# A change to a kernel

A Trainium2 kernel in raw Bass. Each change is traced through the code before it is run; then its result is given, and at the end why.

## The inputs

From the reference program:

~~~python
kernel_name = 'mk_adaln_ffn_d2_seqx_r8_5d6784'
~~~

The reference program's inputs, by name, type and shape:

~~~text
x: float32 [128, 32, 512]
cond_128: float32 [128, 128]
fside_S_0: float32 [32]
L0_cond_W0: float32 [128, 128]
L0_cond_b0: float32 [128]
L0_cond_W1: float32 [128, 128]
L0_cond_b1: float32 [128]
L0_cond_W2: float32 [128, 8]
L0_cond_b2: float32 [8]
L0_cond_weight: float32 [8, 32, 32, 1]
L0_cond_bias_k: float32 [8, 32]
L0_ffn_W_up: float32 [512, 512]
L0_ffn_gate_w: float32 [4, 512]
L0_ffn_expert_bias: float32 [4]
L0_ffn_lora_A: float32 [4, 8, 512]
L0_ffn_lora_B: float32 [4, 512, 8]
L1_cond_weight: float32 [32, 8, 9]
L1_cond_c_weight: float32 [32, 128]
L1_ffn_W_base: float32 [512, 512]
L1_ffn_b_base: float32 [512]
L1_ffn_W_gate: float32 [8, 512]
L1_ffn_A: float32 [8, 16, 512]
L1_ffn_B: float32 [8, 512, 16]
~~~

## The kernel

This version passes the check below. Parts that the changes do not touch are left out, as marked.

~~~python
from contextlib import ExitStack
import concourse.bass as bass
from concourse import mybir
ALU = mybir.AluOpType
ACT = mybir.ActivationFunctionType
AX_X = mybir.AxisListType.X
F32 = mybir.dt.float32
F32R = mybir.dt.float32r
U32 = mybir.dt.uint32
P = 128
B = 128
C = 32
H = 512
SPT = P // C
NT = B // SPT
NQ = 4
NM = H // NQ
KC = H // P
E0, R0 = 4, 8
Z0 = E0 * R0
E1, R1 = 8, 16
KATT = 8
TAPS = 9
GROUPS = 4
GC = C // GROUPS
SLOTS = TAPS + NQ - 1
PAD = NM + 2
HALF = H // 2
L0W = H + Z0 + E0
L1W = HALF + P + E1
XQ = 16 * SPT
EARLY = 4 * P
REST = 3
LOWEST = -3.4028234663852886e38
def adaln_ffn(nc, x, cond, fside, W0, b0, W1, b1, W2, b2, wmix, bias_k, w_up, gate_w,
# ... lines 36 to 38 left out
    rows_dram = nc.dram_tensor("agg_rows", [B * C], F32, kind="Internal").ap()
    with ExitStack() as ctx:
        def sb(name, shape, dt=F32):
            return ctx.enter_context(nc.sbuf_tensor(name, shape, dt))
        def sem(name):
            return ctx.enter_context(nc.semaphore(name))
        def bank(name, banks=1):
            return ctx.enter_context(nc.psum_tensor(name, [P, banks, 512], F32))
        ps_mix, ps_conv, ps_turn, ps_ct = (bank(n) for n in ("ps_mix", "ps_conv", "ps_turn", "ps_ct"))
        ps_up, ps_base = bank("ps_up", 2), bank("ps_base", 2)
# ... lines 49 to 62 left out
        iota8, iota_e = sb("iota8", [P, E1]), sb("iota_e", [P, E0, R0])
# ... lines 64 to 83 left out
        lane_rep = sb("lane_rep", [P, SPT, C])
        lb_rep = sb("lb_rep", [P, NQ, 3, E0, R0])
        b1m_t = sb("b1m_t", [P, NQ, E1, R1])
        xt = sb("xt", [P, 2, H])
        prod, gsum = sb("prod", [P, C, KATT]), sb("gsum", [P, C])
        mix_w = sb("mix_w", [P, SPT, C])
        y32, y_hi, y_lo = sb("y32", [P, KC, P]), sb("y_hi", [P, KC, P], F32R), sb("y_lo", [P, KC, P], F32R)
        gl0, m80, ix0 = sb("gl0", [P, 8]), sb("m80", [P, 8]), sb("ix0", [P, 8], U32)
        ixf0, zm, zc = sb("ixf0", [P, 1]), sb("zm", [P, E0, R0]), sb("zc", [P, 3, Z0], F32R)
        zT = sb("zT", [3 * Z0, P], F32R)
        x1p = sb("x1p", [P, NQ, NM])
        x1b = sb("x1b", [P, 2, H])
        xq = sb("xq", [P, SPT, PAD])
        xq_hi, xq_lo = sb("xq_hi", [P, SPT, PAD], F32R), sb("xq_lo", [P, SPT, PAD], F32R)
        c32, c_hi, c_lo = sb("c32", [P, SPT, NM]), sb("c_hi", [P, NQ, P], F32R), sb("c_lo", [P, NQ, P], F32R)
        m81, ix1, ixf1 = sb("m81", [P, 8]), sb("ix1", [P, 8], U32), sb("ixf1", [P, 2])
        d2, e2, esum, erec = sb("d2", [P, 2]), sb("e2", [P, 2]), sb("esum", [P, 1]), sb("erec", [P, 1])
        r0, r1, route = sb("r0", [P, E1]), sb("r1", [P, E1]), sb("route", [P, E1])
        hw = sb("hw", [P, E1, R1])
        hT_hi, hT_lo = sb("hT_hi", [P, P], F32R), sb("hT_lo", [P, P], F32R)
        ot = sb("ot", [P, 2, H])
        in_cond, in_mlp = sem("in_cond"), [sem(f"in_mlp{n}") for n in range(3)]
        in_mix, in_bias, in_ctx, in_conv = sem("in_mix"), sem("in_bias"), sem("in_ctx"), sem("in_conv")
        in_rows, in_b1 = sem("in_rows"), sem("in_b1")
# ... lines 108 to 111 left out
        xq_in, stored = sem("xq_in"), [sem("stored0"), sem("stored1")]
        ident_zero, ident_ready, consts_ready = sem("ident_zero"), sem("ident_ready"), sem("consts_ready")
        wctx_turned, wctx_copied, table_loaded = sem("wctx_turned"), sem("wctx_copied"), sem("table_loaded")
        masks_ready, taps_zero, taps_ready = sem("masks_ready"), sem("taps_zero"), sem("taps_ready")
# ... lines 116 to 125 left out
        wmix_copied, lane_copied, lb_copied, b1_copied = (sem("wmix_copied"), sem("lane_copied"),
                                                          sem("lb_copied"), sem("b1_copied"))
        fill_done, fill_hi, fill_lo = sem("fill_done"), sem("fill_hi"), sem("fill_lo")
        prod_done, gsum_done, mixw_done = sem("prod_done"), sem("gsum_done"), sem("mixw_done")
        mix_done, y32_done, yhi_done, ylo_done = sem("mix_done"), sem("y32_done"), sem("yhi_done"), sem("ylo_done")
        up_done, gate0_step, z_ready, zt_done, zT_ready = (sem("up_done"), sem("gate0_step"), sem("z_ready"),
                                                           sem("zt_done"), sem("zT_ready"))
        upgate_done, basegate_done = sem("upgate_done"), sem("basegate_done")
        lb_done, x1_done, x1b_done = sem("lb_done"), sem("x1_done"), sem("x1b_done")
        xqhi_done, xqlo_done, ct_done = sem("xqhi_done"), sem("xqlo_done"), sem("ct_done")
        conv_done, c32_done, chi_done, clo_done = sem("conv_done"), sem("c32_done"), sem("chi_done"), sem("clo_done")
        base_done, gate1_step, d2_ready, e2_ready, hw_done = (sem("base_done"), sem("gate1_step"), sem("d2_ready"),
                                                              sem("e2_ready"), sem("hw_done"))
        ht_done, hthi_done, htlo_done = sem("ht_done"), sem("hthi_done"), sem("htlo_done")
        delta_done, out_done = sem("delta_done"), sem("out_done")
        fills = []
        for q in range(NQ):
            cols = slice(q * NM, (q + 1) * NM)
            fills.append(((in_up[q * 2 // NQ], 16), [wup_raw[:, q, k * P:(k + 1) * P] for k in range(KC)], KC, NM,
                          up_hi[:, :, cols], up_lo[:, :, cols]))
        ga = [ga_raw[:, k * P:(k + 1) * P] for k in range(KC)]
        fills.append(((in_small0, 48), ga, KC, Z0 + E0, up_hi[:, :, H:L0W], up_lo[:, :, H:L0W]))
        LB_FILL = len(fills)
        fills.append(((lb_copied, 1), [lb_rep[:, q].rearrange("m a e r -> m (a e r)")
                                        for q in range(NQ)], NQ, NM, None, None))
        fills.append(((in_gate, 16), [g1_raw[:, q:H:NQ] for q in range(NQ)], NQ, E1,
                      base_hi[:, :, 0, HALF + P:L1W], base_lo[:, :, 0, HALF + P:L1W]))
# ... lines 153 to 160 left out
        NF = len(fills)
        NF0 = LB_FILL + 1
        NF1, NF2 = NF0 + 1, NF0 + 1 + NQ
# ... lines 164 to 170 left out
        def fill_bank(n, parts=P):
            _, _, cnt, width, hi, _ = fills[n]
            v = bank_of[n][0:parts, 0:cnt * width].rearrange("p (k d) -> p k d", k=cnt)
            if hi is not None and len(hi.shape) == 4:
                v = v.rearrange("p (j k) d -> p j k d", j=2)
            return v
        def once(tile):
            return not isinstance(tile, int) or 0 <= tile < NT
        def after(eng, sem, count):
            if not isinstance(count, int) or count > 0:
                eng.wait_ge(sem, count)
        FIRST, LAST = 4, NT - 2
        STEPS = NT + 2
        def iterate(eng, body):
            for i in range(FIRST):
                body(i, i % 2)
            with eng.Fori(FIRST // 2, LAST // 2) as pair:
                body(pair * 2, 0)
                body(pair * 2 + 1, 1)
            for i in range(LAST, STEPS):
                body(i, i % 2)
        def pair_count(i, par, off):
            return (i + (off - (par + off) % 2)) * 8 + 16
        def position_major(c):
            return c[:].rearrange("m p (b o) -> m b p o", b=SPT)
        block = ctx.enter_context(nc.Block())
        @block.sync
        def _(sp):
            def load_x(t, par):
                sp.dma_start(xt[:, par], x_rows[bass.ds(t * P, P), :]).then_inc(x_in[par], 16)
            def load_base(half):
                k2 = slice(half * KC // 2, (half + 1) * KC // 2)
                sp.dma_start(wbase_raw[:, k2], w_base.rearrange("(k p) h -> p k h", p=P)[:, k2])\
                    .then_inc(in_base, 16)
            sp.dma_start(cond_s[:], cond).then_inc(in_cond, 16)
            sp.dma_start(W0_s[:], W0).then_inc(in_mlp[0], 16)
            sp.dma_start(b0_s[:], b0.rearrange("(p a) -> p a", a=1)).then_inc(in_mlp[0], 16)
            sp.dma_start(W1_s[:], W1).then_inc(in_mlp[1], 16)
            sp.dma_start(b1_s[:], b1.rearrange("(p a) -> p a", a=1)).then_inc(in_mlp[1], 16)
            sp.dma_start(W2_s[:], W2).then_inc(in_mlp[2], 16)
            sp.dma_start(b2_s[:], b2.partition_broadcast(P)).then_inc(in_mlp[2], 16)
            sp.dma_start(biask_s[:], bias_k).then_inc(in_bias, 16)
            sp.dma_start(wmix_s[:], wmix.rearrange("k o i a -> o k (i a)")).then_inc(in_mix, 16)
            for half in range(2):
                q2 = slice(half * NQ // 2, (half + 1) * NQ // 2)
                sp.dma_start(wup_raw[:, q2], w_up.rearrange("(m q) h -> m q h", q=NQ)[:, q2])\
                    .then_inc(in_up[half], 16)
                if half == 0:
                    load_x(0, 0)
            sp.dma_start(wctx_s[:], wctx).then_inc(in_ctx, 16)
            load_base(0)
            sp.wait_ge(aggb_ready, 1)
            sp.dma_start(rows_dram.rearrange("(b o) -> b o", b=B), agg_b[:]).then_inc(rows_out, 16)
            load_base(1)
            sp.wait_ge(rows_out, 16)
            sp.dma_start(rows[:, 0:EARLY], rows_dram[0:EARLY].partition_broadcast(P)).then_inc(rows_in[0], 16)
            load_x(1, 1)
            sp.dma_start(g1_raw[:], w_gate).then_inc(in_gate, 16)
            sp.dma_start(ebias_s[:], ebias.partition_broadcast(P)).then_inc(in_rows, 16)
            for q in range(NQ):
                sp.dma_start(fside_s[q * C:(q + 1) * C], fside.rearrange("(o a) -> o a", a=1))\
                    .then_inc(in_fside, 16)
            sp.dma_start(a1_raw[:], a1.rearrange("e r d -> (e r) d")).then_inc(in_a1, 16)
            sp.dma_start(bbase_s[:], b_base.partition_broadcast(P)).then_inc(in_rows, 16)
            def body(i, par):
                if once(i):
                    sp.wait_ge(x1_done, i + 1)
                    after(sp, xqlo_done, i)
                    for b in range(SPT):
                        sp.dma_start(xq[:, b, 1:1 + NM], x1p[b * C:(b + 1) * C]).then_inc(xq_in, 16)
                    if not isinstance(i, int) or i + 2 < NT:
                        load_x(i + 2, par)
                if isinstance(i, int) and i < REST:
                    part = (B * C - EARLY) // REST
                    cols = slice(EARLY + i * part, B * C if i == REST - 1 else EARLY + (i + 1) * part)
                    sp.dma_start(rows[:, cols], rows_dram[cols].partition_broadcast(P)).then_inc(rows_in[1], 16)
                if once(i - 2):
                    sp.wait_ge(out_done, i - 1)
                    sp.dma_start(out_rows[bass.ds((i - 2) * P, P), :], ot[:, par]).then_inc(stored[par], 16)
            iterate(sp, body)
            for par in range(2):
                sp.wait_ge(stored[par], 16 * (NT // 2))
        @block.gpsimd
        def _(pool):
            pool.memset(ident[:], 0.0).then_inc(ident_zero, 1)
            pool.wait_ge(ident_zero, 1)
            pool.affine_select(out=ident[:], in_=ident[:], compare_op=ALU.not_equal, fill=1.0, base=0,
                               pattern=[[-1, P]], channel_multiplier=1).then_inc(ident_ready, 1)
            pool.dma_start(ga_raw[0:Z0], lora_a.rearrange("e r h -> (e r) h")).then_inc(in_small0, 16)
            pool.dma_start(ga_raw[Z0:Z0 + E0], gate_w).then_inc(in_small0, 16)
            pool.dma_start(lb_raw[:].rearrange("m e q r -> m e (q r)"),
                           lora_b.rearrange("e (m q) r -> m e (q r)", q=NQ)).then_inc(in_small0, 16)
            pool.dma_start(wconv_s[:], wconv.rearrange("o i k -> o (i k)")).then_inc(in_conv, 16)
            pool.iota(iota8[:], [[1, E1]], base=0, channel_multiplier=0,
                      allow_small_or_imprecise_dtypes=True).then_inc(consts_ready, 1)
            pool.iota(iota_e[:], [[1, E0], [0, R0]], base=0, channel_multiplier=0,
                      allow_small_or_imprecise_dtypes=True).then_inc(consts_ready, 1)
            pool.memset(xq[:], 0.0).then_inc(consts_ready, 1)
            def make_prod(t):
                after(pool, gsum_done, t)
                pool.tensor_tensor(prod[:], wmix_t[:], att_b[:, bass.ds(t, 1), :].to_broadcast([P, C, KATT]),
                                   ALU.mult).then_inc(prod_done, 1)
            pool.wait_ge(in_small0, 48)
            for n in range(3):
                cp = pool.tensor_copy(lb_rep[:, :, n], lb_raw[:].rearrange("m e q r -> m q e r"))
            cp.then_inc(lb_copied, 1)
            pool.wait_ge(attb_ready, 1)
            pool.wait_ge(wmix_ready, 1)
            make_prod(0)
            make_prod(1)
            pool.dma_start(b1m_raw[:].rearrange("m e q r -> m e (q r)"),
                           bb1.rearrange("e (m q) r -> m e (q r)", q=NQ)).then_inc(in_b1, 16)
            pool.wait_ge(y32_done, 1)
            pool.wait_ge(yhi_done, 1)
            pool.tensor_tensor(y_lo[:], y32[:], y_hi[:], ALU.subtract).then_inc(ylo_done, 1)
            pool.wait_ge(in_b1, 16)
            pool.tensor_copy(b1m_t[:], b1m_raw[:].rearrange("m e q r -> m q e r")).then_inc(b1_copied, 1)
            def body(i, par):
                if once(i - 1):
                    pool.wait_ge(xqhi_done, i)
                    pool.wait_ge(xq_in, i * XQ)
                    pool.tensor_tensor(xq_lo[:], xq[:], xq_hi[:], ALU.subtract).then_inc(xqlo_done, 1)
                if once(i + 2):
                    make_prod(i + 2)
                if once(i + 1):
                    pool.wait_ge(y32_done, i + 2)
                    pool.wait_ge(yhi_done, i + 2)
                    pool.tensor_tensor(y_lo[:], y32[:], y_hi[:], ALU.subtract).then_inc(ylo_done, 1)
                if isinstance(i, int) and i == 0:
                    pool.wait_ge(in_rows, 32)
                if once(i):
                    pool.wait_ge(x1_done, i + 1)
                    after(pool, out_done, i - 1)
                    pool.tensor_tensor(x1b[:, par].rearrange("p (m q) -> p m q", q=NQ),
                                       x1p[:].rearrange("p q m -> p m q"),
                                       bbase_s[:].rearrange("p (m q) -> p m q", q=NQ),
                                       ALU.add).then_inc(x1b_done, 1)
            iterate(pool, body)
        @block.scalar
        def _(act):
# ... lines 311 to 314 left out
            act.wait_ge(table_loaded, 1)
            act.activation(h1T[:], ps_mix[:, 0, 0:P], ACT.Gelu, bias=b0_s[:, 0:1]).then_inc(gelu_done, 1)
            act.wait_ge(in_mlp[1], 32)
            act.wait_ge(mlp_done, 2)
            act.activation(h2T[:], ps_mix[:, 0, 0:P], ACT.Gelu, bias=b1_s[:, 0:1]).then_inc(gelu_done, 1)
            act.activation(ex[:, 0:1], ident[:, 0:1], ACT.Exp).then_inc(table_loaded, 1)
            def high_part(n):
                act.wait_ge(fill_done, n + 1)
                if n == LB_FILL:
                    v = fill_bank(n, 3 * Z0)
                    act.activation(lb_w[0:2 * Z0].rearrange("p (k d) -> p k d", k=NQ), v[0:2 * Z0],
                                   ACT.Copy).then_inc(fill_hi, 1)
                    act.activation(lb_tmp[2 * Z0:].rearrange("p (k d) -> p k d", k=NQ), v[2 * Z0:],
                                   ACT.Copy).then_inc(fill_hi, 1)
                else:
                    act.activation(fills[n][4], fill_bank(n), ACT.Copy).then_inc(fill_hi, 1)
            def y_high(t):
                act.wait_ge(y32_done, t + 1)
                act.activation(y_hi[:], y32[:], ACT.Copy).then_inc(yhi_done, 1)
            act.wait_ge(att_step, 3)
            act.wait_ge(table_loaded, 2)
            act.activation(ex[:], lg[:], ACT.Exp, bias=negm[:, 0:1], accum_out=exsum[:, 0:1]).then_inc(exp_done, 1)
            act.wait_ge(taps_ready, 1)
            for q in range(NQ):
                act.activation(taps_q[:, :, :, q],
                               taps[:, :, :, q:q + SLOTS].rearrange("o g i s -> o s (g i)"), ACT.Copy)\
                    .then_inc(taps_ready, 1)
            for n in range(LB_FILL):
# ... lines 343 to 345 left out
            act.wait_ge(conv_turned, 1)
            act.activation(conv_hi[:], ps_mix[:, 0, 0:SLOTS * C].rearrange("p (s o) -> p s o", s=SLOTS),
                           ACT.Copy).then_inc(convhi_ready, 1)
            high_part(NF0)
            def body(i, par):
                if once(i - 2):
                    act.wait_ge(d2_ready, i - 1)
                    act.activation(e2[:], d2[:], ACT.Exp, accum_out=esum[:, 0:1]).then_inc(e2_ready, 1)
                if once(i - 1):
                    if isinstance(i, int) and i == 1:
                        act.wait_ge(consts_ready, 3)
                    act.wait_ge(xq_in, i * XQ)
                    after(act, conv_done, i - 1)
                    act.activation(xq_hi[:], xq[:], ACT.Copy).then_inc(xqhi_done, 1)
                if once(i - 2):
                    act.wait_ge(ht_done, i - 1)
                    act.activation(hT_hi[:], ps_turn[:, 0, 0:P], ACT.Copy).then_inc(hthi_done, 1)
                if isinstance(i, int) and i == 0:
                    high_part(NF1)
                    high_part(NF1 + 1)
                if once(i):
                    act.wait_ge(zt_done, i + 1)
                    act.activation(zT[:], ps_turn[0:3 * Z0, 0, 0:P], ACT.Copy).then_inc(zT_ready, 1)
                if isinstance(i, int) and i == 0:
                    for n in range(NF1 + 2, NF2):
                        high_part(n)
                if once(i - 1):
                    act.wait_ge(ct_done, i)
                    for half in range(2):
                        q2 = slice(half * NQ // 2, (half + 1) * NQ // 2)
                        act.activation(position_major(c_hi)[:, :, q2],
                                       ps_ct[:, 0].rearrange("m (b p o) -> m b p o", b=SPT, p=NQ)[:, :, q2],
                                       ACT.Copy).then_inc(chi_done, 1)
                if once(i + 1):
                    y_high(i + 1)
                if isinstance(i, int) and i == 0:
                    for n in range(NF2, NF):
                        high_part(n)
            iterate(act, body)
        @block.vector
        def _(dve):
# ... lines 387 to 396 left out
            dve.memset(taps[:], 0.0).then_inc(taps_zero, 1)
            def low_part(n):
                dve.wait_ge(fill_hi, n + 1 + (n >= LB_FILL))
                if n == LB_FILL:
                    dve.tensor_tensor(lb_w[2 * Z0:].rearrange("p (k d) -> p k d", k=NQ),
                                      fill_bank(n, 3 * Z0)[2 * Z0:],
                                      lb_tmp[2 * Z0:].rearrange("p (k d) -> p k d", k=NQ),
                                      ALU.subtract).then_inc(fill_lo, 1)
                else:
                    dve.tensor_tensor(fills[n][5], fill_bank(n), fills[n][4], ALU.subtract).then_inc(fill_lo, 1)
            def mix_sums(t):
                dve.wait_ge(prod_done, t + 1)
                dve.tensor_reduce(gsum[:], prod[:], AX_X, ALU.add).then_inc(gsum_done, 1)
            def mix_blocks(t, half):
                if half == 0:
                    dve.wait_ge(gsum_done, t + 1)
                    after(dve, mix_done, t)
                b2 = slice(half * SPT // 2, (half + 1) * SPT // 2)
                dve.tensor_tensor(mix_w[:, b2], gsum[:].unsqueeze(1).to_broadcast([P, SPT // 2, C]),
                                  quad[:, b2].unsqueeze(2).to_broadcast([P, SPT // 2, C]), ALU.mult)\
                    .then_inc(mixw_done, 1)
            def y_sum(t):
                if isinstance(t, int) and t == EARLY // P:
                    dve.wait_ge(rows_in[1], 16 * REST)
                dve.wait_ge(mix_done, t + 1)
                after(dve, ylo_done, t)
                dve.tensor_tensor(y32[:], ps_mix[:, 0].rearrange("p (k r) -> p k r", k=KC),
                                  rows[:, bass.ds(t * P, P)].unsqueeze(1).to_broadcast([P, KC, P]),
                                  ALU.add).then_inc(y32_done, 1)
            dve.wait_ge(cond_turned, 1)
            dve.tensor_copy(condT[:], ps_mix[:, 0, 0:P]).then_inc(cond_copied, 1)
# ... lines 428 to 430 left out
            dve.wait_ge(masks_ready, 5)
            dve.tensor_copy(lane_rep[:], lane4[:].unsqueeze(2).to_broadcast([P, SPT, C])).then_inc(lane_copied, 1)
            dve.wait_ge(in_mlp[2], 32)
            dve.wait_ge(mlp_done, 3)
            dve.tensor_tensor(lg[:], ps_mix[:, 0, 0:KATT], b2_s[:], ALU.add).then_inc(att_step, 1)
            dve.wait_ge(att_step, 1)
            dve.reduce_max(mx[:], lg[:], AX_X).then_inc(att_step, 1)
            dve.wait_ge(att_step, 2)
            dve.tensor_scalar(negm[:], mx[:], -1.0, None, ALU.mult).then_inc(att_step, 1)
            dve.wait_ge(exp_done, 1)
            dve.reciprocal(exrec[:], exsum[:]).then_inc(att_step, 1)
            dve.wait_ge(att_step, 4)
            dve.tensor_scalar(att[:], ex[:], exrec[:, 0:1], None, ALU.mult).then_inc(att_step, 1)
            dve.wait_ge(att_step, 5)
            dve.wait_ge(masks_ready, 5)
# ... lines 446 to 452 left out
            dve.tensor_tensor(taps[:, :, :, NQ - 1:NQ - 1 + TAPS],
                              wconv_s[:].rearrange("o (i k) -> o i k", k=TAPS).unsqueeze(1)
                              .to_broadcast([C, GROUPS, GC, TAPS]),
                              group_of[:].unsqueeze(2).unsqueeze(3).to_broadcast([C, GROUPS, GC, TAPS]),
                              ALU.mult).then_inc(taps_ready, 1)
            dve.wait_ge(aggb_done, 1)
            dve.tensor_copy(agg_b[:], ps_mix[:, 0, 0:C]).then_inc(aggb_ready, 1)
            dve.wait_ge(wmix_turned, 1)
            dve.tensor_copy(wmix_t[:], ps_ct[:, 0, 0:KATT * C].rearrange("p (k o) -> p o k", k=KATT))\
                .then_inc(wmix_ready, 1)
            dve.wait_ge(attb_done, 1)
            dve.tensor_copy(att_b[:], ps_conv[:, 0, 0:NT * KATT].rearrange("p (t k) -> p t k", k=KATT))\
                .then_inc(attb_ready, 1)
            mix_sums(0)
            mix_blocks(0, 0)
            mix_blocks(0, 1)
            low_part(0)
            low_part(1)
            dve.wait_ge(wctx_turned, 1)
            dve.tensor_copy(wctxT[:], ps_conv[:, 0, 0:C].unsqueeze(1).to_broadcast([P, NQ, C])).then_inc(wctx_copied, 1)
            low_part(2)
            dve.wait_ge(rows_in[0], 16)
            y_sum(0)
            for n in range(3, NF0):
                low_part(n)
            dve.wait_ge(ctx_done, 1)
            dve.wait_ge(in_fside, 64)
            dve.tensor_scalar(biasT[:], ps_conv[:, 0, 0:B], fside_s[:, 0:1], None, ALU.add).then_inc(ctx_ready, 1)
            dve.wait_ge(convhi_ready, 1)
            dve.wait_ge(fill_hi, NF0 + 2)
            dve.tensor_tensor(conv_lo[:], ps_mix[:, 0, 0:SLOTS * C].rearrange("p (s o) -> p s o", s=SLOTS),
                              conv_hi[:], ALU.subtract).then_inc(conv_ready, 1)
            low_part(NF0)
            dve.wait_ge(in_rows, 32)
            def turned_low(t):
                dve.wait_ge(hthi_done, t + 1)
                dve.tensor_tensor(hT_lo[:], ps_turn[:, 0, 0:P], hT_hi[:], ALU.subtract).then_inc(htlo_done, 1)
            def x1_sum(t, par):
                dve.wait_ge(lb_done, t + 1)
                after(dve, xq_in, t * XQ)
                after(dve, x1b_done, t)
                dve.tensor_tensor(x1p[:].rearrange("p (j q) m -> p j q m", j=2),
                                  ps_up[:, :, 0:HALF].rearrange("p j (q m) -> p j q m", q=2),
                                  xt[:, par].rearrange("p (m j q) -> p j q m", j=2, q=2), ALU.add)\
                    .then_inc(x1_done, 1)
            G1 = 6
            G0 = 4
            def body(i, par):
                if once(i - 2):
                    t = i - 2
                    logits = ps_base[:, 0, HALF + P:L1W]
                    dve.wait_ge(basegate_done, t + 1)
                    if once(i + 1):
                        mix_sums(i + 1)
                    dve.max(m81[:], logits).then_inc(gate1_step, 1)
                    dve.wait_ge(gate1_step, t * G1 + 1)
                    dve.tensor_scalar(d2[:], m81[:, 0:2], m81[:, 0:1], None, ALU.subtract).then_inc(d2_ready, 1)
                    dve.max_index(ix1[:], m81[:], logits).then_inc(gate1_step, 1)
                    dve.wait_ge(gate1_step, t * G1 + 2)
                    dve.tensor_copy(ixf1[:], ix1[:, 0:2]).then_inc(gate1_step, 1)
                    dve.wait_ge(e2_ready, t + 1)
                    dve.reciprocal(erec[:], esum[:]).then_inc(gate1_step, 1)
                    dve.wait_ge(gate1_step, t * G1 + 3)
                    dve.tensor_scalar(r0[:], iota8[:], ixf1[:, 0:1], e2[:, 0:1], ALU.is_equal, ALU.mult)
                    dve.tensor_scalar(r1[:], iota8[:], ixf1[:, 1:2], e2[:, 1:2], ALU.is_equal, ALU.mult)\
                        .then_inc(gate1_step, 1)
                    dve.wait_ge(gate1_step, t * G1 + 5)
                    dve.tensor_tensor(route[:], r0[:], r1[:], ALU.add).then_inc(gate1_step, 1)
                    dve.wait_ge(gate1_step, t * G1 + 6)
                    after(dve, ht_done, t)
                    dve.scalar_tensor_tensor(
                        hw[:], ps_base[:, 0, HALF:HALF + P].rearrange("p (e r) -> p e r", r=R1),
                        erec[:, 0:1], route[:].unsqueeze(2).to_broadcast([P, E1, R1]),
                        ALU.mult, ALU.mult).then_inc(hw_done, 1)
                elif once(i + 1):
                    mix_sums(i + 1)
                if once(i):
                    dve.wait_ge(upgate_done, i + 1)
                    dve.tensor_tensor(gl0[:, 0:E0], ps_up[:, 1, HALF + Z0:HALF + Z0 + E0], ebias_s[:], ALU.add)\
                        .then_inc(gate0_step, 1)
                    dve.wait_ge(gate0_step, i * G0 + 1)
                    if once(i + 1):
                        mix_blocks(i + 1, 0)
                    dve.max(m80[:], gl0[:]).then_inc(gate0_step, 1)
                    dve.wait_ge(gate0_step, i * G0 + 2)
                    if once(i + 1):
                        mix_blocks(i + 1, 1)
                    dve.max_index(ix0[:], m80[:], gl0[:]).then_inc(gate0_step, 1)
                    dve.wait_ge(gate0_step, i * G0 + 3)
                    dve.tensor_copy(ixf0[:], ix0[:, 0:1]).then_inc(gate0_step, 1)
                    dve.wait_ge(gate0_step, i * G0 + 4)
                    dve.scalar_tensor_tensor(zm[:], iota_e[:], ixf0[:, 0:1],
                                             ps_up[:, 1, HALF:HALF + Z0].rearrange("p (e r) -> p e r", r=R0),
                                             ALU.is_equal, ALU.mult).then_inc(z_ready, 1)
                    dve.wait_ge(z_ready, i * 3 + 1)
                    after(dve, zt_done, i)
                    dve.tensor_copy(zc[:, 0:3:2], zm[:].rearrange("p e r -> p (e r)").unsqueeze(1)
                                    .to_broadcast([P, 2, Z0])).then_inc(z_ready, 1)
                    dve.wait_ge(z_ready, i * 3 + 2)
                    dve.tensor_tensor(zc[:, 1], zm[:].rearrange("p e r -> p (e r)"), zc[:, 0], ALU.subtract)\
                        .then_inc(z_ready, 1)
                if once(i - 2):
                    turned_low(i - 2)
                if isinstance(i, int) and i == 0:
                    low_part(NF1)
                    low_part(NF1 + 1)
                final = isinstance(i, int) and i == NT - 1
                if final:
                    x1_sum(i, par)
                if once(i - 1):
                    dve.wait_ge(conv_done, i)
                    after(dve, ct_done, i - 1)
                    for half in range(2):
                        b2 = slice(half * SPT // 2, (half + 1) * SPT // 2)
                        dve.tensor_tensor(c32[:, b2], ps_conv[:, 0].rearrange("p (b m) -> p b m", b=SPT)[:, b2],
                                          biasT[:, bass.ds((i - 1) * SPT + half * (SPT // 2), SPT // 2)].unsqueeze(2)
                                          .to_broadcast([P, SPT // 2, NM]), ALU.add).then_inc(c32_done, 1)
                if once(i - 2):
                    dve.wait_ge(delta_done, i - 1)
                    dve.wait_ge(x1b_done, i - 1)
                    after(dve, stored[par], pair_count(i, par, -4))
                    dve.tensor_tensor(ot[:, par].rearrange("p (j d) -> p j d", j=2), ps_base[:, :, 0:HALF],
                                      x1b[:, par].rearrange("p (j d) -> p j d", j=2), ALU.add)\
                        .then_inc(out_done, 1)
                if once(i) and not final:
                    x1_sum(i, par)
                if once(i - 1):
                    dve.wait_ge(chi_done, i * 2)
                    dve.tensor_tensor(position_major(c_lo),
                                      ps_ct[:, 0].rearrange("m (b p o) -> m b p o", b=SPT, p=NQ),
                                      position_major(c_hi), ALU.subtract).then_inc(clo_done, 1)
                if once(i + 1):
                    y_sum(i + 1)
                if isinstance(i, int) and i == 0:
                    for n in range(NF1 + 2, NF):
                        low_part(n)
            iterate(dve, body)
        @block.tensor
        def _(pe):
            pe.wait_ge(ident_ready, 1)
            def fill(n):
                load, blocks, cnt, width, _, _ = fills[n]
                pe.wait_ge(*load)
                if bank_free[n]:
                    pe.wait_ge(*bank_free[n])
                for k, src in enumerate(blocks):
                    rows_in_, cols = src.shape[0], width
                    outp = 3 * Z0 if n == LB_FILL else P
                    mm = pe.transpose(bank_of[n][0:outp, k * cols:(k + 1) * cols], src,
                                      ident[0:rows_in_, 0:rows_in_])
                mm.then_inc(fill_done, 1)
# ... lines 604 to 629 left out
            def turn_hw(t):
                pe.wait_ge(hw_done, t + 1)
                pe.wait_ge(zT_ready, t + 2 if once(t + 1) else NT)
                pe.transpose(ps_turn[:, 0, 0:P], hw[:].rearrange("p e r -> p (e r)"), ident[:])\
                    .then_inc(ht_done, 1)
            def turn_z(t):
                pe.wait_ge(z_ready, t * 3 + 3)
                after(pe, htlo_done, t - 1)
                after(pe, zT_ready, t)
                pe.transpose(ps_turn[0:3 * Z0, 0, 0:P], zc[:].rearrange("p a z -> p (a z)").bitcast(F32),
                             ident[:]).then_inc(zt_done, 1)
            def lora_delta(t):
                pe.wait_ge(zT_ready, t + 1)
                for j in range(2):
                    mm = pe.matmul(ps_up[:, j, 0:HALF], zT[:], lb_w[:, j * HALF:(j + 1) * HALF],
                                   start=False, stop=True, skip_group_check=True)
                mm.then_inc(lb_done, 1)
            def mix(t, par):
                pe.wait_ge(x_in[par], pair_of_x(t, par))
                pe.wait_ge(mixw_done, (t + 1) * 2)
                if isinstance(t, int) and t == 1:
                    pe.wait_ge(conv_ready, 1)
                    pe.wait_ge(fill_lo, NF1)
                for k in range(KC):
                    mm = pe.matmul(ps_mix[:, 0, k * P:(k + 1) * P], xt[:, par, k * P:(k + 1) * P],
                                   mix_w[:].rearrange("p b o -> p (b o)"), start=True, stop=True)
                mm.then_inc(mix_done, 1)
            def pair_of_x(t, par):
                return (t - par) * 8 + 16
# ... lines 659 to 675 left out
            mm.then_inc(conv_turned, 1)
            pe.wait_ge(fill_lo, LB_FILL)
            def body(i, par):
                if once(i):
                    pe.wait_ge(yhi_done, i + 1)
                    after(pe, x1_done, i)
                    for j, cols, done in ((1, slice(HALF, L0W), upgate_done), (0, slice(0, HALF), up_done)):
# ... lines 683 to 692 left out
                        mm.then_inc(done, 1)
                if isinstance(i, int) and i == 0:
                    for n in range(NF1, NF2):
                        fill(n)
                    pe.wait_ge(fill_lo, NF0)
                if isinstance(i, int) and i == 1:
                    pe.wait_ge(consts_ready, 3)
                    pe.wait_ge(fill_lo, NF)
                final = isinstance(i, int) and i == NT - 1
                last = isinstance(i, int) and i >= NT
                if once(i - 2) and not last:
                    turn_hw(i - 2)
                if once(i - 1):
                    pe.wait_ge(xqhi_done, i)
                    after(pe, c32_done, (i - 1) * 2)
                    for part, (rhs, weights) in enumerate(((xq_hi, (conv_hi, conv_lo)), (xq_lo, (conv_hi,)))):
                        if part == 1:
                            if last:
                                turn_hw(i - 2)
                            if final:
                                lora_delta(i)
                            pe.wait_ge(xqlo_done, i)
                        for w in weights:
                            for d in (-1, 0, 1):
                                s = NQ - NQ * d
                                mm = pe.matmul(ps_conv[:, 0], w[:, s:s + NQ].rearrange("p s o -> p (s o)"),
                                               rhs[:, :, 1 + d:1 + d + NM], start=(w is conv_hi and part == 0
                                                                                   and d == -1),
                                               stop=(part == 1 and d == 1), skip_group_check=True)
                            if final and part == 0 and w is conv_hi:
                                turn_z(i)
                    mm.then_inc(conv_done, 1)
                elif last:
                    turn_hw(i - 2)
                if once(i) and not final:
                    turn_z(i)
                if once(i - 2):
                    pe.wait_ge(hthi_done, i - 1)
                    for n, (lhs, w) in enumerate(((hT_hi, b1_hi), (hT_hi, b1_lo), (hT_lo, b1_hi))):
                        if n == 2:
                            pe.wait_ge(htlo_done, i - 1)
                        for j in range(2):
                            mm = pe.matmul(ps_base[:, j, 0:HALF], lhs[:], w[:, j * HALF:(j + 1) * HALF],
                                           start=False, stop=(n == 2), skip_group_check=True)
                    mm.then_inc(delta_done, 1)
                if once(i) and not final:
                    lora_delta(i)
                if once(i - 1):
# ... lines 741 to 767 left out
_INS = ['x', 'cond_128', 'fside_S_0', 'L0_cond_W0', 'L0_cond_b0', 'L0_cond_W1', 'L0_cond_b1', 'L0_cond_W2',
# ... lines 769 to 771 left out
def kernel(**inputs):
# ... lines 773 to 778 left out
    for name in _INS:
        a = _np.ascontiguousarray(inputs[name])
        arrays[f"in_{name}"] = a
        args.append(nc.dram_tensor(f"in_{name}", a.shape, _mybir.dt.from_np(a.dtype), kind="ExternalInput").ap())
    out = nc.dram_tensor("out_x", (B, C, H), F32, kind="ExternalOutput")
# ... lines 784 to 786 left out
~~~

## The check

Each version is built for the chip and then run in the instruction-level simulator with its race detector on. The run must end, and the outputs must be finite and agree with the reference within bounds. A version can fail by a data race, a semaphore race, a deadlock, NaN or inf, wrong values, a read of memory that it has not written, or a refusal by the build. The simulator fills memory that was never written with NaN and refuses most reads of bytes that still belong to an earlier tile.

## Change 1, to the kernel above

~~~diff
--- before.py
+++ after.py
@@ -89,16 +89,16 @@
         mix_w = sb("mix_w", [P, SPT, C])
         y32, y_hi, y_lo = sb("y32", [P, KC, P]), sb("y_hi", [P, KC, P], F32R), sb("y_lo", [P, KC, P], F32R)
         gl0, m80, ix0 = sb("gl0", [P, 8]), sb("m80", [P, 8]), sb("ix0", [P, 8], U32)
-        ixf0, zm, zc = sb("ixf0", [P, 1]), sb("zm", [P, E0, R0]), sb("zc", [P, 3, Z0], F32R)
+        zm = sb("zm", [P, 3, Z0])
         zT = sb("zT", [3 * Z0, P], F32R)
         x1p = sb("x1p", [P, NQ, NM])
         x1b = sb("x1b", [P, 2, H])
         xq = sb("xq", [P, SPT, PAD])
         xq_hi, xq_lo = sb("xq_hi", [P, SPT, PAD], F32R), sb("xq_lo", [P, SPT, PAD], F32R)
         c32, c_hi, c_lo = sb("c32", [P, SPT, NM]), sb("c_hi", [P, NQ, P], F32R), sb("c_lo", [P, NQ, P], F32R)
-        m81, ix1, ixf1 = sb("m81", [P, 8]), sb("ix1", [P, 8], U32), sb("ixf1", [P, 2])
-        d2, e2, esum, erec = sb("d2", [P, 2]), sb("e2", [P, 2]), sb("esum", [P, 1]), sb("erec", [P, 1])
-        r0, r1, route = sb("r0", [P, E1]), sb("r1", [P, E1]), sb("route", [P, E1])
+        m81, ix1 = sb("m81", [P, 8]), sb("ix1", [P, 8], U32)
+        e2, den, erec = sb("e2", [P, 1]), sb("den", [P, 1]), sb("erec", [P, 1])
+        r1, route = sb("r1", [P, E1]), sb("route", [P, E1])
         hw = sb("hw", [P, E1, R1])
         hT_hi, hT_lo = sb("hT_hi", [P, P], F32R), sb("hT_lo", [P, P], F32R)
         ot = sb("ot", [P, 2, H])
@@ -134,8 +134,9 @@
         lb_done, x1_done, x1b_done = sem("lb_done"), sem("x1_done"), sem("x1b_done")
         xqhi_done, xqlo_done, ct_done = sem("xqhi_done"), sem("xqlo_done"), sem("ct_done")
         conv_done, c32_done, chi_done, clo_done = sem("conv_done"), sem("c32_done"), sem("chi_done"), sem("clo_done")
-        base_done, gate1_step, d2_ready, e2_ready, hw_done = (sem("base_done"), sem("gate1_step"), sem("d2_ready"),
-                                                              sem("e2_ready"), sem("hw_done"))
+        base_done, gate1_step, m81_ready, e2_ready, hw_done = (sem("base_done"), sem("gate1_step"), sem("m81_ready"),
+                                                               sem("e2_ready"), sem("hw_done"))
+        zhi_done, slots_ready = sem("zhi_done"), sem("slots_ready")
         ht_done, hthi_done, htlo_done = sem("ht_done"), sem("hthi_done"), sem("htlo_done")
         delta_done, out_done = sem("delta_done"), sem("out_done")
         fills = []
@@ -267,7 +268,7 @@
                       allow_small_or_imprecise_dtypes=True).then_inc(consts_ready, 1)
             pool.memset(xq[:], 0.0).then_inc(consts_ready, 1)
             def make_prod(t):
-                after(pool, gsum_done, t)
+                after(pool, gsum_done, t * 2)
                 pool.tensor_tensor(prod[:], wmix_t[:], att_b[:, bass.ds(t, 1), :].to_broadcast([P, C, KATT]),
                                    ALU.mult).then_inc(prod_done, 1)
             pool.wait_ge(in_small0, 48)
@@ -349,8 +350,8 @@
             high_part(NF0)
             def body(i, par):
                 if once(i - 2):
-                    act.wait_ge(d2_ready, i - 1)
-                    act.activation(e2[:], d2[:], ACT.Exp, accum_out=esum[:, 0:1]).then_inc(e2_ready, 1)
+                    act.wait_ge(m81_ready, i - 1)
+                    act.activation(e2[:], m81[:, 0:1], ACT.Exp, bias=m81[:, 1:2], scale=-1.0).then_inc(e2_ready, 1)
                 if once(i - 1):
                     if isinstance(i, int) and i == 1:
                         act.wait_ge(consts_ready, 3)
@@ -365,7 +366,7 @@
                     high_part(NF1 + 1)
                 if once(i):
                     act.wait_ge(zt_done, i + 1)
-                    act.activation(zT[:], ps_turn[0:3 * Z0, 0, 0:P], ACT.Copy).then_inc(zT_ready, 1)
+                    act.activation(zT[:], ps_turn[0:3 * Z0, 0, 0:P], ACT.Copy).then_inc(zhi_done, 1)
                 if isinstance(i, int) and i == 0:
                     for n in range(NF1 + 2, NF2):
                         high_part(n)
@@ -404,12 +405,14 @@
                                       ALU.subtract).then_inc(fill_lo, 1)
                 else:
                     dve.tensor_tensor(fills[n][5], fill_bank(n), fills[n][4], ALU.subtract).then_inc(fill_lo, 1)
-            def mix_sums(t):
-                dve.wait_ge(prod_done, t + 1)
-                dve.tensor_reduce(gsum[:], prod[:], AX_X, ALU.add).then_inc(gsum_done, 1)
+            def mix_sums(t, half):
+                if half == 0:
+                    dve.wait_ge(prod_done, t + 1)
+                o2 = slice(half * C // 2, (half + 1) * C // 2)
+                dve.tensor_reduce(gsum[:, o2], prod[:, o2], AX_X, ALU.add).then_inc(gsum_done, 1)
             def mix_blocks(t, half):
                 if half == 0:
-                    dve.wait_ge(gsum_done, t + 1)
+                    dve.wait_ge(gsum_done, t * 2 + 2)
                     after(dve, mix_done, t)
                 b2 = slice(half * SPT // 2, (half + 1) * SPT // 2)
                 dve.tensor_tensor(mix_w[:, b2], gsum[:].unsqueeze(1).to_broadcast([P, SPT // 2, C]),
@@ -463,7 +466,8 @@
             dve.wait_ge(attb_done, 1)
             dve.tensor_copy(att_b[:], ps_conv[:, 0, 0:NT * KATT].rearrange("p (t k) -> p t k", k=KATT))\
                 .then_inc(attb_ready, 1)
-            mix_sums(0)
+            mix_sums(0, 0)
+            mix_sums(0, 1)
             mix_blocks(0, 0)
             mix_blocks(0, 1)
             low_part(0)
@@ -495,37 +499,44 @@
                                   ps_up[:, :, 0:HALF].rearrange("p j (q m) -> p j q m", q=2),
                                   xt[:, par].rearrange("p (m j q) -> p j q m", j=2, q=2), ALU.add)\
                     .then_inc(x1_done, 1)
-            G1 = 6
-            G0 = 4
+            def z_low(t):
+                dve.wait_ge(zhi_done, t + 1)
+                dve.tensor_tensor(zT[Z0:2 * Z0], ps_turn[Z0:2 * Z0, 0, 0:P], zT[Z0:2 * Z0], ALU.subtract)\
+                    .then_inc(zT_ready, 1)
+            G1 = 5
+            G0 = 3
+            slots = ps_base[:, 0, L1W:L1W + E1]
             def body(i, par):
                 if once(i - 2):
                     t = i - 2
                     logits = ps_base[:, 0, HALF + P:L1W]
                     dve.wait_ge(basegate_done, t + 1)
                     if once(i + 1):
-                        mix_sums(i + 1)
-                    dve.max(m81[:], logits).then_inc(gate1_step, 1)
+                        mix_sums(i + 1, 0)
+                    dve.max(m81[:], logits).then_inc(m81_ready, 1)
+                    dve.wait_ge(m81_ready, t + 1)
+                    if once(i + 1):
+                        mix_sums(i + 1, 1)
+                    dve.max_index(ix1[:], m81[:], logits).then_inc(gate1_step, 1)
+                    dve.wait_ge(e2_ready, t + 1)
+                    dve.tensor_scalar(den[:], e2[:], 1.0, None, ALU.add).then_inc(gate1_step, 1)
                     dve.wait_ge(gate1_step, t * G1 + 1)
-                    dve.tensor_scalar(d2[:], m81[:, 0:2], m81[:, 0:1], None, ALU.subtract).then_inc(d2_ready, 1)
-                    dve.max_index(ix1[:], m81[:], logits).then_inc(gate1_step, 1)
+                    dve.scalar_tensor_tensor(r1[:], slots, ix1[:, 1:2], e2[:].to_broadcast([P, E1]),
+                                             ALU.is_equal, ALU.mult).then_inc(gate1_step, 1)
                     dve.wait_ge(gate1_step, t * G1 + 2)
-                    dve.tensor_copy(ixf1[:], ix1[:, 0:2]).then_inc(gate1_step, 1)
-                    dve.wait_ge(e2_ready, t + 1)
-                    dve.reciprocal(erec[:], esum[:]).then_inc(gate1_step, 1)
+                    dve.reciprocal(erec[:], den[:]).then_inc(gate1_step, 1)
                     dve.wait_ge(gate1_step, t * G1 + 3)
-                    dve.tensor_scalar(r0[:], iota8[:], ixf1[:, 0:1], e2[:, 0:1], ALU.is_equal, ALU.mult)
-                    dve.tensor_scalar(r1[:], iota8[:], ixf1[:, 1:2], e2[:, 1:2], ALU.is_equal, ALU.mult)\
+                    dve.scalar_tensor_tensor(route[:], slots, ix1[:, 0:1], r1[:], ALU.is_equal, ALU.add)\
                         .then_inc(gate1_step, 1)
                     dve.wait_ge(gate1_step, t * G1 + 5)
-                    dve.tensor_tensor(route[:], r0[:], r1[:], ALU.add).then_inc(gate1_step, 1)
-                    dve.wait_ge(gate1_step, t * G1 + 6)
                     after(dve, ht_done, t)
                     dve.scalar_tensor_tensor(
                         hw[:], ps_base[:, 0, HALF:HALF + P].rearrange("p (e r) -> p e r", r=R1),
                         erec[:, 0:1], route[:].unsqueeze(2).to_broadcast([P, E1, R1]),
                         ALU.mult, ALU.mult).then_inc(hw_done, 1)
                 elif once(i + 1):
-                    mix_sums(i + 1)
+                    mix_sums(i + 1, 0)
+                    mix_sums(i + 1, 1)
                 if once(i):
                     dve.wait_ge(upgate_done, i + 1)
                     dve.tensor_tensor(gl0[:, 0:E0], ps_up[:, 1, HALF + Z0:HALF + Z0 + E0], ebias_s[:], ALU.add)\
@@ -539,23 +550,15 @@
                         mix_blocks(i + 1, 1)
                     dve.max_index(ix0[:], m80[:], gl0[:]).then_inc(gate0_step, 1)
                     dve.wait_ge(gate0_step, i * G0 + 3)
-                    dve.tensor_copy(ixf0[:], ix0[:, 0:1]).then_inc(gate0_step, 1)
-                    dve.wait_ge(gate0_step, i * G0 + 4)
-                    dve.scalar_tensor_tensor(zm[:], iota_e[:], ixf0[:, 0:1],
-                                             ps_up[:, 1, HALF:HALF + Z0].rearrange("p (e r) -> p e r", r=R0),
+                    after(dve, zt_done, i)
+                    dve.scalar_tensor_tensor(zm[:], iota_e[:].rearrange("p e r -> p (e r)").unsqueeze(1)
+                                             .to_broadcast([P, 3, Z0]), ix0[:, 0:1],
+                                             ps_up[:, 1, HALF:HALF + Z0].unsqueeze(1).to_broadcast([P, 3, Z0]),
                                              ALU.is_equal, ALU.mult).then_inc(z_ready, 1)
-                    dve.wait_ge(z_ready, i * 3 + 1)
-                    after(dve, zt_done, i)
-                    dve.tensor_copy(zc[:, 0:3:2], zm[:].rearrange("p e r -> p (e r)").unsqueeze(1)
-                                    .to_broadcast([P, 2, Z0])).then_inc(z_ready, 1)
-                    dve.wait_ge(z_ready, i * 3 + 2)
-                    dve.tensor_tensor(zc[:, 1], zm[:].rearrange("p e r -> p (e r)"), zc[:, 0], ALU.subtract)\
-                        .then_inc(z_ready, 1)
                 if once(i - 2):
                     turned_low(i - 2)
-                if isinstance(i, int) and i == 0:
-                    low_part(NF1)
-                    low_part(NF1 + 1)
+                if once(i):
+                    z_low(i)
                 final = isinstance(i, int) and i == NT - 1
                 if final:
                     x1_sum(i, par)
@@ -586,6 +589,9 @@
                 if isinstance(i, int) and i == 0:
                     for n in range(NF1 + 2, NF):
                         low_part(n)
+                    dve.wait_ge(consts_ready, 1)
+                    dve.wait_ge(fill_lo, NF)
+                    dve.tensor_copy(slots, iota8[:]).then_inc(slots_ready, 1)
             iterate(dve, body)
         @block.tensor
         def _(pe):
@@ -633,10 +639,11 @@
                 pe.transpose(ps_turn[:, 0, 0:P], hw[:].rearrange("p e r -> p (e r)"), ident[:])\
                     .then_inc(ht_done, 1)
             def turn_z(t):
-                pe.wait_ge(z_ready, t * 3 + 3)
+                pe.wait_ge(z_ready, t + 1)
                 after(pe, htlo_done, t - 1)
                 after(pe, zT_ready, t)
-                pe.transpose(ps_turn[0:3 * Z0, 0, 0:P], zc[:].rearrange("p a z -> p (a z)").bitcast(F32),
+                pe.transpose(ps_turn[0:3 * Z0, 0, 0:P],
+                             zm[:].rearrange("p a z -> p (a z)"),
                              ident[:]).then_inc(zt_done, 1)
             def lora_delta(t):
                 pe.wait_ge(zT_ready, t + 1)
@@ -698,6 +705,7 @@
                 if isinstance(i, int) and i == 1:
                     pe.wait_ge(consts_ready, 3)
                     pe.wait_ge(fill_lo, NF)
+                    pe.wait_ge(slots_ready, 1)
                 final = isinstance(i, int) and i == NT - 1
                 last = isinstance(i, int) and i >= NT
                 if once(i - 2) and not last:
@@ -711,6 +719,8 @@
                                 turn_hw(i - 2)
                             if final:
                                 lora_delta(i)
+                            elif once(i):
+                                turn_z(i)
                             pe.wait_ge(xqlo_done, i)
                         for w in weights:
                             for d in (-1, 0, 1):
@@ -724,7 +734,7 @@
                     mm.then_inc(conv_done, 1)
                 elif last:
                     turn_hw(i - 2)
-                if once(i) and not final:
+                if once(i) and not once(i - 1):
                     turn_z(i)
                 if once(i - 2):
                     pe.wait_ge(hthi_done, i - 1)
~~~

### Trace

1. The diff, in order.
 - Buffers: `ixf0`, `zc`, `ixf1`, `d2`, `esum`, `r0` go; `zm` becomes [P,3,32] F32; `e2` becomes [P,1]; `den` is new.
 - Semaphores: `d2_ready` becomes `m81_ready`; `zhi_done` and `slots_ready` are new.
 - Pool: `make_prod` waits `gsum_done` at t*2.
 - ACT: `e2` = Exp(m81[1] - m81[0]); the `zT` copy now increments `zhi_done`.
 - DVE: `mix_sums` is split in halves; `z_low` is added; G1=5, G0=3; `slots` = ps_base bank 0 columns 392:400; the gate 1 and gate 0 chains are rewritten.
 - DVE body: after `turned_low`, the `i == 0` block with `low_part(NF1)` and `low_part(NF1 + 1)` is replaced by `z_low(i)`; at the end of trip 0 two waits and a copy into `slots` are added.
 - PE: `turn_z` waits `z_ready` at t+1 and moves before conv part 1; a `slots_ready` wait is added at i == 1.

2. `gsum_done`: each tile gives two increments. `make_prod(0)` has no wait, `make_prod(1)` waits 2 (both halves of tile 0), and in a middle trip `make_prod(i+2)` waits 2i+4, which is tiles 0 to i+1. `mix_blocks(t, 0)` waits 2t+2. The counts agree, and `prod` is not overwritten while either half is unread.

3. Gate 1 chain. Per tile, `gate1_step` goes up by `max_index` (1), `den` (2), `r1` (3), `erec` (4), `route` (5). `r1` waits 5t+1 for `ix1` and has `e2_ready` before it; the reciprocal waits 5t+2 for `den`; `route` waits 5t+3 for `r1`; `hw` waits 5t+5 for both `route` and `erec`. The Trainium skill's VectorE page lets a pointer scalar be read at its own dtype, converted on load, so U32 `ix1[:, 1:2]` against fp32 indices is meaningful. `slots` is the single PSUM tensor input in each of the two instructions. The softmax is the same one: weight 1 for the top entry, exp(l2-l1) for the second, divided by 1+e2.

4. Gate 0. `gate0_step` has add (1), max (2), max_index (3); the `zm` write waits 3i+3, then `after(dve, zt_done, i)` protects the previous tile's transpose. `z_ready` rises once a tile, matching PE's t+1. All three copies are written before the transpose reads them.

5. `zT`: ACT writes all 96 partitions rounded to F32R, then `z_low` waits `zhi_done` and rewrites partitions 32:64 as PSUM minus the rounded value. The order high, low, high matches the old `zc` layout. The PSUM and SBUF inputs both start at partition 32. `lora_delta` waits `zT_ready` t+1, now raised after the low part, so ACT and DVE reads of `ps_turn` are ordered by `zhi_done`.

6. Does the moved `turn_z` form a cycle? At i=0 the conv branch is not entered, and `once(i) and not once(i - 1)` calls `turn_z(0)`. In a middle trip it stands before `xqlo_done`, needing `htlo_done` i-1, which `turned_low(i-2)` gives after `turn_hw(i-2)`; DVE does that before `z_low(i)`. In the final trip, `turn_z` stays in part 0 and `lora_delta` in part 1, with `elif` preventing a second call. After that `once(i)` is false. Every tile is turned exactly once, with no cycle seen here.

7. The removed `low_part` block: does anything else call these two? The DVE calls printed after the change are `low_part(0)`, `low_part(1)`, `low_part(2)`, `for n in range(3, NF0)`, `low_part(NF0)`, and in trip 0 `for n in range(NF1 + 2, NF)`. With NF1 = NF0+1, indices 0 to NF0 give NF0+1 increments, and the tail gives NF-NF1-2. The total is NF-2. Before the change the two missing calls brought it to exactly NF. No added line calls `low_part(NF1)` or `low_part(NF1 + 1)`, and only `low_part` is seen to increment `fill_lo`.

8. Who waits for the full count? The added line in DVE trip 0 is `dve.wait_ge(fill_lo, NF)`, after the tail loop, on the very engine that makes the increments. With the counter at NF-2 at most, that engine has no further `low_part` to issue, so the wait is never met. PE's `pe.wait_ge(fill_lo, NF)` at i == 1 is blocked likewise. `slots_ready` is never raised.

9. Can the stop come sooner? `bank_free`, in left-out lines, may make PE's `fill` wait on `fill_lo` of the skipped fills; that would stop PE before `turn_z(0)`, hence `z_low(0)` on `zhi_done`. That is a hang as well. The low halves of those two fills stay unwritten (`fills[n][5]`), but the printed base waits at i == 1 stand in PE's path before PE reads them in trip 1.

10. Could a build refusal or race precede it? `slots` ends at column 400 of 512, inside the bank and above L1W=392. Its write is fp32, legal in PSUM. Activation bias is a [P,1] operand. Nothing printed shows a refusal. Trip 0 leaves `ps_turn` and `zm` ordered by steps 4 and 5.

11. Weighing: the missing pair of `low_part` calls leaves `fill_lo` two short on every schedule, and DVE waits on its own unreachable count in trip 0. The forecast is a deadlock, before any value could be compared.

Verdict before the run: it deadlocks (chance of passing: 3 in 100).

### Result

The version deadlocked.

~~~text
DeadlockException: Deadlock detected!
simulate(): machine quiescent with 15 timeline(s) still parked — deadlock:
  The program has branches, so an instruction said to be still to come may never run.
  Core 0: DVE is stuck at I-629 (TensorCopy, kernel.py:594): fill_lo (Sem160) is 11 and must be >= 13. Everything found on this core that adds to it has run; DVE I-626 (TensorTensor, kernel.py:407) is the last
~~~

## Trying a fix

Step 7 found it: the change dropped `low_part(NF1)` and `low_part(NF1 + 1)`. With NF1 = 7 and NF = 13, DVE's calls total 11, the value of `fill_lo` in the message, while step 8's own-engine wait needs 13. Both calls must return.

~~~diff
--- before.py
+++ after.py
@@ -558,4 +558,7 @@
                 if once(i - 2):
                     turned_low(i - 2)
+                if isinstance(i, int) and i == 0:
+                    low_part(NF1)
+                    low_part(NF1 + 1)
                 if once(i):
                     z_low(i)
~~~

Two more increments bring `fill_lo` to 13, so the copy into `slots` runs and `slots_ready` releases PE. The calls stand before `z_low(0)`, where ACT's two high parts also precede its `zT` copy, so no cycle is added. The remaining risk is later code that the hang hid: the U32 pointer scalars in gate 1, `slots` surviving beside the base matmuls, and the moved `turn_z`. Their printed counts agree, so a pass is likely. Chance of passing: 84 in 100.

The patched version passed the check.

The run confirms that the two restored calls let the program end with values inside the bounds; the patched version was not run on a chip. It cures the fault: `fill_lo` reaches the full count and the two fills get their low halves back. It keeps all that the change added, and gives up only the removal of those calls. The order of the calls against `z_low(0)` was not tested separately.

## Why change 1 failed

The deciding rule comes from the code: a wait for at least a count needs increments that add up to it, and an engine that waits for its own increments must have issued them all earlier. Before the change, the two calls in trip 0 completed the count that PE awaits at `i == 1`, so that wait was met. On a chip the same wait would hang (not run): the Trainium skill's page on debugging hangs lists unsatisfiable semaphore waits as a cause.

The trace in hindsight. Steps 7 and 8 decided it, and both hold.

Step 9 rested on left-out lines. The result settles its question whether `bank_free` stops PE before `turn_z(0)`: DVE passed `z_low(0)` and the tail loop, so nothing stopped it earlier. Its remark that the skipped low halves stay unwritten leans on unprinted fill entries, and no run shows a read of them. The patched version's pass is consistent with steps 2 to 6 and 10, which found the rest of the change sound.

To carry over. When an edit removes calls, recount every semaphore that they raised against each wait on it, including waits that the same edit adds on the raising engine.
